# A change to a kernel

A Trainium2 kernel in Tile for eight cores. Each change is traced through the code before it is run; then its result is given, and at the end why.

## The inputs

From the reference program:

~~~python
kernel_name = 'mk_conv_attn_hybrid_d2_conv_nchw2048_r4_cdaf0f'
~~~

The reference program's inputs, by name, type and shape, before any split over the cores:

~~~text
x: bfloat16 [8, 512, 16, 16]
L0_conv_cfc_w: bfloat16 [512, 3]
L0_conv_bn_w: bfloat16 [512]
L0_conv_bn_b: bfloat16 [512]
L1_attn_w_q: bfloat16 [512, 512]
L1_attn_w_k: bfloat16 [512, 512]
L1_attn_w_v: bfloat16 [512, 512]
L1_attn_w_o: bfloat16 [512, 512]
L1_ffn_gate_w: bfloat16 [8, 512]
L1_ffn_wg: bfloat16 [8, 512, 256]
L1_ffn_wu: bfloat16 [8, 512, 256]
L1_ffn_wd: bfloat16 [8, 256, 512]
L1_ffn_sg: bfloat16 [512, 512]
L1_ffn_su: bfloat16 [512, 512]
L1_ffn_sd: bfloat16 [512, 512]
~~~

## The kernel

This version passes the check below.

~~~python
import numpy as np
import concourse.bass as bass
from concourse import mybir
F32 = mybir.dt.float32
BF16 = mybir.dt.bfloat16
ALU = mybir.AluOpType
ACT = mybir.ActivationFunctionType
AX = mybir.AxisListType
NT = 33
GRID = np.round(0.5 * np.sinh(np.linspace(-1, 1, NT + 1) * np.arcsinh(130.0)) * 64) / 64
SC = float(1.0 / np.sqrt(32.0) / 30.0)
BIG = 1e12
def input_shard_spec():
    return {"x": (("core_a", "core_b", "hbm"), None, None, None)}
def _const_table():
    w = np.diff(GRID)
    first = lambda a: np.concatenate([a[:1], np.diff(a), [0.0]])
    dT = np.concatenate([GRID[:1], np.diff(GRID)])
    dT[-1] = 0.0
    rows = np.concatenate([GRID, dT, first(NT / w)[: NT + 1], first(w / NT**3)[: NT + 1], np.arange(NT + 1)])
    rows = np.repeat(rows.reshape(1, -1), 128, 0)
    ph = np.repeat(np.array([[0.5, 0.5, 0.5, 0.5, -0.5]]), 128, 0)
    return np.concatenate([rows, ph], 1).astype(np.float32)
def kernel(tc, ins, outs):
    nc = tc.nc
    out = outs[0]
    tab = _const_table()
    NC_ = tab.shape[1]
    V, G, A, PE = nc.vector, nc.gpsimd, nc.scalar, nc.tensor
    with (
        tc.sbuf_pool(name="sb", bufs=1) as sb,
        tc.sbuf_pool(name="moe", bufs=4) as mp,
        tc.psum_pool(name="ps", bufs=1) as ps,
        tc.manual_schedule(
            engines={
                mybir.EngineType.PE,
                mybir.EngineType.Activation,
                mybir.EngineType.DVE,
                mybir.EngineType.Pool,
            }
        ),
    ):
        _cnt = [0]
        def T(shape, dt, name):
            return sb.tile(shape, dt, name=name)
        def PP(tag="a", bufs=4, dt=F32):
            _cnt[0] += 1
            n = 512 if dt == F32 else 1024
            return ps.tile([128, n], dt, name=f"p{tag}{_cnt[0]}", tag=tag, bufs=bufs)
        def GU(dt=F32):
            return PP("gu", 3, dt)
        xt = T([128, 4, 256], BF16, "xt")
        nc.sync.dma_start(out=xt[:], in_=ins["x"].rearrange("b (p k) h w -> p (b k) (h w)", k=4))
        ct = T([128, NC_], F32, "ct")
        nc.sync.dma_start(out=ct[:], in_=nc.inline_tensor(tab, name="ctab")[:, :])
        wnat = {}
        wna = [sb.tile([128, 2, 2048], BF16, name=f"wna{i}", tag=f"wn{i}") for i in range(2)]
        for n in ("q", "k", "v"):
            wnat[n] = wna["qkv".index(n) // 2][:, "qkv".index(n) % 2, :].rearrange("p (g i) -> p g i", g=4)
            nc.sync.dma_start(out=wnat[n], in_=ins["L1_attn_w_" + n].rearrange("(g p) i -> p g i", p=128))
        cw3 = T([128, 4, 3], BF16, "cw3")
        nc.sync.dma_start(out=cw3[:], in_=ins["L0_conv_cfc_w"].rearrange("(p k) j -> p k j", k=4))
        bnw = T([128, 4], BF16, "bnw")
        bnb = T([128, 4], BF16, "bnb")
        nc.sync.dma_start(out=bnw[:], in_=ins["L0_conv_bn_w"].rearrange("(p k) -> p k", k=4))
        nc.sync.dma_start(out=bnb[:], in_=ins["L0_conv_bn_b"].rearrange("(p k) -> p k", k=4))
        wnat["o"] = wna[1][:, 1, :].rearrange("p (g i) -> p g i", g=4)
        nc.sync.dma_start(out=wnat["o"], in_=ins["L1_attn_w_o"].rearrange("(p k) i -> p k i", k=4))
        gwn = T([8, 512], BF16, "gwn")
        nc.sync.dma_start(out=gwn[:], in_=ins["L1_ffn_gate_w"][:, :])
        sgu = {}
        for n in ("sg", "su"):
            sgu[n] = T([128, 4, 512], BF16, n)
            nc.sync.dma_start(out=sgu[n][:], in_=ins["L1_ffn_" + n].rearrange("(p k) i -> p k i", k=4))
        sd = T([128, 4, 512], BF16, "sd")
        nc.sync.dma_start(out=sd[:], in_=ins["L1_ffn_sd"].rearrange("(t p) h -> p t h", p=128))
        wg, wu, wd = [], [], []
        for e in range(8):
            wg.append(T([128, 4, 256], BF16, f"wg{e}"))
            wu.append(T([128, 4, 256], BF16, f"wu{e}"))
            wd.append(T([128, 2, 512], BF16, f"wd{e}"))
            nc.sync.dma_start(out=wg[e][:], in_=ins["L1_ffn_wg"][e].rearrange("(p k) i -> p k i", k=4))
            nc.sync.dma_start(out=wu[e][:], in_=ins["L1_ffn_wu"][e].rearrange("(p k) i -> p k i", k=4))
            nc.sync.dma_start(out=wd[e][:], in_=ins["L1_ffn_wd"][e].rearrange("(t p) h -> p t h", p=128))
        thr0, dT, dI, dW, iota = [ct[:, i * (NT + 1) : (i + 1) * (NT + 1)] for i in range(5)]
        pexp = ct[:, 5 * (NT + 1) : 5 * (NT + 1) + 5]
        mhalf = pexp[:, 4:5]
        warm = T([128, 1], F32, "warm")
        G.memset(warm[:], 0.0)
        A.activation(warm[:], warm[:], ACT.Tanh)
        onesb = T([128, 128], BF16, "onesb")
        G.memset(onesb[:], 1.0)
        identf = T([128, 128], F32, "identf")
        G.memset(identf[:], 1.0)
        G.affine_select(identf[:], identf[:], [[-1, 128]], ALU.is_equal, 0.0, base=0, channel_multiplier=1)
        ident = identf[:]
        bdt = T([128, 32, 4], F32, "bdt")
        G.memset(bdt[:], 1.0 / 4096.0)
        G.affine_select(bdt[:], bdt[:], [[-4, 32], [0, 4]], ALU.is_ge, 0.0, base=0, channel_multiplier=1)
        G.affine_select(bdt[:], bdt[:], [[4, 32], [0, 4]], ALU.is_ge, 0.0, base=3, channel_multiplier=-1)
        bd = bdt[:].rearrange("p a b -> p (a b)")
        identb = T([128, 128], BF16, "identb")
        G.tensor_copy(identb[:], ident)
        onesm = T([128, 128], BF16, "onesm")
        G.memset(onesm[:], 1.0 / 512.0)
        maskb = T([128, 128], BF16, "maskb")
        G.memset(maskb[:], 0.0)
        G.affine_select(maskb[:], maskb[:], [[-1, 128]], ALU.is_ge, -1e30, base=0, channel_multiplier=1)
        vaug = [T([128, 16, 33], BF16, f"va{i}") for i in range(2)]
        for i in range(2):
            G.memset(vaug[i][:, :, 32:33], 1.0)
        def dummy(n):
            d = PP("y", 1)
            for _ in range(n):
                PE.matmul(d[:, 0:128], lhsT=onesb[:], rhs=onesb[:], start=True, stop=True, skip_group_check=True)
        st = T([128, 2, 4], F32, "st")
        U01 = T([128, 2, 4], F32, "U01")
        U = T([128, 3, 4], F32, "U")
        junk = T([128, 256], BF16, "junk")
        for k in range(4):
            A.activation(junk[:], xt[:, k, :], ACT.Square, accum_out=st[:, 1, k : k + 1])
        V.tensor_reduce(out=st[:, 0, :], in_=xt[:], axis=AX.X, op=ALU.add)
        V.tensor_reduce(out=U01[:, 1, :], in_=xt[:], axis=AX.X, op=ALU.max)
        gst = PP()
        PE.matmul(gst[:, 0:8], lhsT=bd, rhs=st[:].rearrange("p a k -> p (a k)"), start=True, stop=True)
        pw = T([128, 5], F32, "pw")
        cv = T([128, 4], F32, "cv")
        V.scalar_tensor_tensor(cv[:], st[:, 0, :], -1.0 / 256.0, st[:, 0, :], ALU.mult, ALU.mult)
        V.tensor_scalar(U01[:, 0, :], st[:, 0, :], 1.0 / 256.0, None, ALU.mult)
        V.tensor_tensor(cv[:], st[:, 1, :], cv[:], ALU.add)
        gs = T([128, 2], F32, "gs")
        V.tensor_reduce(out=gs[:], in_=gst[:, 0:8].rearrange("p (a k) -> p a k", a=2), axis=AX.X, op=ALU.add)
        gm = gs[:, 0:1]
        ngm = T([128, 1], F32, "ngm")
        V.tensor_reduce(out=ngm[:], in_=gst[:, 0:4], axis=AX.X, op=ALU.add, negate=True)
        V.tensor_scalar(pw[:, 0:4], cv[:], 1.0 / 255.0, 0.0, ALU.mult, ALU.max)
        gv = T([128, 1], F32, "gv")
        V.scalar_tensor_tensor(gv[:], ngm[:], gm, gs[:, 1:2], ALU.mult, ALU.add)
        V.tensor_scalar(pw[:, 4:5], gv[:], 0.0, 1e-5, ALU.max, ALU.add)
        pr = T([128, 5], F32, "pr")
        G.tensor_tensor(pr[:], pw[:], pexp, ALU.pow)
        cstd = pr[:, 0:4]
        rstd = pr[:, 4:5]
        V.tensor_scalar(U[:, 0:2, :], U01[:], gm, rstd, ALU.subtract, ALU.mult)
        V.tensor_scalar(U[:, 2, :], cstd, rstd, None, ALU.mult)
        hr = T([128, 2], F32, "hr")
        G.tensor_scalar(hr[:, 0:1], rstd, 0.5, 0.0, ALU.mult, ALU.add)
        G.tensor_scalar(hr[:, 1:2], rstd, 0.5, 1.0, ALU.mult, ALU.add)
        cwb3 = T([128, 3, 4], F32, "cwb3")
        bns = T([128, 4], F32, "bns")
        G.tensor_scalar(bns[:], bnw[:], float(1.0 / np.sqrt(1.0 + 1e-5)), 0.0, ALU.mult, ALU.add)
        G.tensor_tensor(
            cwb3[:], cw3[:].rearrange("p k j -> p j k"), bns[:].unsqueeze(1).to_broadcast([128, 3, 4]), ALU.mult
        )
        gz = T([128, 4, 4], F32, "gz")
        G.tensor_copy(gz[:, 3, :], bnb[:])
        wT = {n: T([128, 4, 512], BF16, "wT" + n) for n in "qkv"}
        woT = T([128, 4, 512], BF16, "woT")
        wos = T([128, 4], F32, "wos")
        womb = T([128, 4], BF16, "womb")
        gateT = T([128, 4, 8], BF16, "gateT")
        def tr_qkv(n, kk):
            pt = GU(BF16)
            for k2 in range(2):
                for g in range(4):
                    PE.transpose(
                        pt[:, k2 * 512 + g * 128 : k2 * 512 + (g + 1) * 128],
                        wnat[n][:, g, kk * 2 + k2 :: 4],
                        identb[:],
                    )
            A.copy(wT[n][:, 2 * kk : 2 * kk + 2, :], pt[:])
        def tr_o(gg):
            pt = GU(BF16)
            for g2 in range(2):
                g = gg * 2 + g2
                for k in range(4):
                    PE.transpose(
                        pt[:, g2 * 512 + k * 128 : g2 * 512 + (k + 1) * 128],
                        wnat["o"][:, k, g * 128 : (g + 1) * 128],
                        identb[:],
                    )
                A.activation(
                    woT[:, g, :], pt[:, g2 * 512 : (g2 + 1) * 512], ACT.Identity, bias=wos[:, g : g + 1]
                )
        def tr_gate():
            pt = GU(BF16)
            for k in range(4):
                PE.transpose(pt[:, k * 8 : (k + 1) * 8], gwn[:, k::4], identb[0:8, 0:8])
            A.copy(gateT[:], pt[:, 0:32])
        def wo_mean():
            wp = PP()
            for g in range(4):
                for k in range(4):
                    PE.matmul(
                        wp[:, g : g + 1],
                        lhsT=wnat["o"][:, k, g * 128 : (g + 1) * 128],
                        rhs=onesm[:, 0:1],
                        start=k == 0,
                        stop=k == 3,
                    )
            A.activation(wos[:], wp[:, 0:4], ACT.Copy, scale=-1.0)
            A.copy(womb[:], wp[:, 0:4])
        tr_qkv("q", 0)
        tr_qkv("q", 1)
        tr_qkv("k", 0)
        fill = [
            [lambda: tr_qkv("k", 1)],
            [lambda: tr_qkv("v", 0)],
            [wo_mean, lambda: tr_qkv("v", 1)],
            [lambda: tr_o(0)],
        ]
        nd = [6, 8, 8, 2]
        Uf = U[:].rearrange("p j k -> p (j k)")
        v = Uf
        m = None
        for r in range(4):
            n0, n = (0, NT + 1) if r in (0, 3) else (1, NT)
            thr = (thr0 if r == 0 else iota)[:, n0 : n0 + n]
            cmpt = T([128, 12, n], BF16, f"cmpt{r}")
            V.tensor_tensor(
                cmpt[:],
                v.unsqueeze(2).to_broadcast([128, 12, n]),
                thr.unsqueeze(1).to_broadcast([128, 12, n]),
                ALU.is_le,
            )
            cnt = PP()
            for c in range(12):
                PE.matmul(cnt[:, 0:n], lhsT=onesb[:], rhs=cmpt[:, c, :], start=c == 0, stop=c == 11)
            for f in fill[r]:
                f()
            dummy(nd[r])
            mj = T([128, NT + 1], F32, f"mj{r}")
            vn = T([128, 12], F32, f"v{r}")
            if r == 0:
                ls = T([128, 3], F32, "ls")
                for i, tb in enumerate((dT, dI, dW)):
                    V.scalar_tensor_tensor(
                        mj[:], cnt[:, 0:n], 767.5, tb, ALU.is_lt, ALU.mult, accum_out=ls[:, i : i + 1]
                    )
                    if i == 1:
                        V.tensor_scalar(vn[:], v, ls[:, 0:1], ls[:, 1:2], ALU.subtract, ALU.mult)
                w3 = T([128, 1], F32, "w3")
                G.tensor_tensor(w3[:], ls[:, 2:3], ls[:, 2:3], ALU.mult)
                G.tensor_tensor(w3[:], w3[:], ls[:, 2:3], ALU.mult)
                cws = T([128, 3, 4], F32, "cws")
                G.tensor_scalar(cws[:], cwb3[:], w3[:], 0.0, ALU.mult, ALU.add)
                v = vn[:]
            else:
                m = T([128, 1], F32, f"m{r}")
                V.tensor_scalar(mj[:, 0:n], cnt[:, 0:n], 767.5, 0.0, ALU.is_lt, ALU.add, accum_out=m[:])
                if r < 3:
                    V.tensor_scalar(vn[:], v, m[:], float(NT), ALU.subtract, ALU.mult)
                    v = vn[:]
        ab = T([128, 2, 12], F32, "ab")
        V.tensor_scalar(ab[:, 0, :], v, m[:], -BIG, ALU.is_gt, ALU.mult)
        V.tensor_scalar(ab[:, 1, :], v, m[:], -BIG, ALU.is_le, ALU.mult)
        V.tensor_tensor(ab[:, 0, :], ab[:, 0, :], v, ALU.add)
        V.tensor_tensor(ab[:, 1, :], ab[:, 1, :], v, ALU.subtract)
        abm = T([128, 2], F32, "abm")
        V.tensor_reduce(out=abm[:], in_=ab[:], axis=AX.X, op=ALU.max)
        abp = PP()
        for i in range(2):
            PE.matmul(
                abp[:, i * 128 : (i + 1) * 128],
                lhsT=abm[:, i : i + 1].to_broadcast([128, 128]),
                rhs=ident,
                start=True,
                stop=True,
            )
        tr_o(1)
        tr_gate()
        dummy(24)
        sel = T([128, 1], F32, "sel")
        mk = T([128, NT + 1], F32, "mk")
        V.tensor_scalar(mk[:], cnt[:, 0 : NT + 1], 768.0, 0.0, ALU.is_equal, ALU.add, accum_out=sel[:])
        V.tensor_scalar(sel[:], sel[:], 1.0, -0.5, ALU.min, ALU.mult)
        AB = T([128, 2], F32, "AB")
        V.tensor_reduce(out=AB[:], in_=abp[:, 0:256].rearrange("p (a t) -> p a t", a=2), axis=AX.X, op=ALU.max)
        dab = T([128, 1], F32, "dab")
        V.tensor_scalar(dab[:], AB[:, 0:1], AB[:, 1:2], sel[:], ALU.add, ALU.mult)
        d1 = T([128, 3, 4], F32, "d1")
        V.tensor_scalar(d1[:], v.rearrange("p (j k) -> p j k", j=3), AB[:, 0:1], dab[:], ALU.subtract, ALU.subtract)
        d2 = T([128, 3, 4], F32, "d2")
        de = T([128, 3, 4], F32, "de")
        V.tensor_tensor(de[:], d1[:], cws[:], ALU.mult)
        V.tensor_tensor(d2[:], d1[:], d1[:], ALU.mult)
        V.tensor_tensor(gz[:, 0:3, :], d2[:], de[:], ALU.mult)
        z = T([128, 4], F32, "z")
        V.tensor_reduce(out=z[:], in_=gz[:].rearrange("p j k -> p k j"), axis=AX.X, op=ALU.add)
        th = T([128, 4], F32, "th")
        A.activation(th[:], z[:], ACT.Tanh, scale=0.5)
        avb = T([128, 2, 4], F32, "avb")
        av, bv = avb[:, 0, :], avb[:, 1, :]
        V.tensor_scalar(av, th[:], hr[:, 0:1], hr[:, 1:2], ALU.mult, ALU.add)
        V.tensor_scalar(bv, av, 1.0, ngm[:], ALU.subtract, ALU.mult)
        avh = T([128, 2, 4], BF16, "avh")
        V.tensor_scalar(avh[:], avb[:], 1.0 / 512.0, None, ALU.mult)
        t1f = [T([128, 4, 128], F32, f"t1f{i}") for i in range(2)]
        c1f = [T([128, 4, 128], F32, f"c1f{i}") for i in range(2)]
        msb = [T([128, 128], F32, f"msb{i}") for i in range(2)]
        cb1 = [[T([128, 2, 128], BF16, f"c1b{i}{h}") for h in range(2)] for i in range(2)]
        Ms = {}
        def t1_part(i, k, eng):
            sl = slice(i * 128, (i + 1) * 128)
            if eng == "V":
                V.tensor_scalar(
                    t1f[i][:, k, :], xt[:, k, sl], avb[:, 0, k : k + 1], avb[:, 1, k : k + 1], ALU.mult, ALU.add
                )
            else:
                A.activation(
                    t1f[i][:, k, :], xt[:, k, sl], ACT.Identity, scale=avb[:, 0, k : k + 1], bias=avb[:, 1, k : k + 1]
                )
        def mean1(i, tag, bufs):
            sl = slice(i * 128, (i + 1) * 128)
            M = PP(tag, bufs)
            Ms[i] = M
            for k in range(4):
                PE.matmul(
                    M[:, 0:128],
                    lhsT=avh[:, 0, k : k + 1].to_broadcast([128, 128]),
                    rhs=xt[:, k, sl],
                    start=k == 0,
                    stop=False,
                )
            for k in range(4):
                PE.matmul(
                    M[:, 0:128],
                    lhsT=avh[:, 1, k : k + 1].to_broadcast([128, 128]),
                    rhs=onesb[:],
                    start=False,
                    stop=k == 3,
                )
        def center1(i, h):
            V.tensor_tensor(
                cb1[i][h][:],
                t1f[i][:, 2 * h : 2 * h + 2, :],
                Ms[i][:, 0:128].unsqueeze(1).to_broadcast([128, 2, 128]),
                ALU.subtract,
            )
        def c1res(i):
            G.tensor_tensor(c1f[i][:], t1f[i][:], msb[i][:].unsqueeze(1).to_broadcast([128, 4, 128]), ALU.subtract)
        def dm(t, n):
            for _ in range(n):
                PE.matmul(t[:, 384:512], lhsT=onesb[:], rhs=onesb[:], start=True, stop=True, skip_group_check=True)
        sq1 = [T([128, 4, 128], BF16, f"sq1{i}") for i in range(2)]
        sq2 = [T([128, 4, 128], BF16, f"sq2{i}") for i in range(2)]
        rcs, rps, vps = {}, {}, {}
        def var_mm(key, sq, tag="a", bufs=4):
            vp = PP(tag, bufs)
            vps[key] = vp
            for k in range(4):
                PE.matmul(vp[:, 0:1], lhsT=sq[:, k, :], rhs=onesm[:, 0:1], start=k == 0, stop=k == 3)
        def var_pow(key):
            ve = T([128, 1], F32, f"ve{key}")
            V.tensor_scalar(ve[:], vps[key][:, 0:1], 1e-5, None, ALU.add)
            rc = T([128, 1], F32, f"rc{key}")
            G.tensor_tensor(rc[:], ve[:], mhalf, ALU.pow)
            rcs[key] = rc
        def row_mm(key, tag="a", bufs=4):
            rp = PP(tag, bufs)
            PE.matmul(rp[:, 0:128], lhsT=rcs[key][:].to_broadcast([128, 128]), rhs=ident, start=True, stop=True)
            rps[key] = rp
        qT = [T([128, 4, 128], BF16, f"qT{i}") for i in range(2)]
        kT = [T([128, 4, 128], BF16, f"kT{i}") for i in range(2)]
        rr = [T([128, 128], F32, f"rr{i}") for i in range(2)]
        pj = {}
        def proj(i, n, tag="a", bufs=4):
            pp = PP(tag, bufs)
            pj[n, i] = pp
            c = lambda k: cb1[i][k // 2][:, k % 2, :]
            if n == "v":
                for k in range(4):
                    PE.matmul(pp[:], lhsT=c(k), rhs=wT["v"][:, k, :], start=k == 0, stop=k == 3)
                return
            for k in range(4):
                for g in range(4):
                    PE.matmul(
                        pp[:, g * 128 : (g + 1) * 128],
                        lhsT=wT[n][:, k, g * 128 : (g + 1) * 128],
                        rhs=c(k),
                        start=k == 0 and g == 0,
                        stop=k == 3,
                        skip_group_check=True,
                    )
        def evac(i, n):
            if n == "v":
                A.activation(
                    vaug[i][:, :, 0:32], pj[n, i][:].rearrange("p (h d) -> p h d", h=16), ACT.Copy, scale=rcs[1, i][:]
                )
            else:
                V.tensor_tensor(
                    (qT if n == "q" else kT)[i][:],
                    pj[n, i][:].rearrange("p (g t) -> p g t", g=4),
                    rr[i][:].unsqueeze(1).to_broadcast([128, 4, 128]),
                    ALU.mult,
                )
        mx = [T([128, i + 1, 16], F32, f"mx{i}") for i in range(2)]
        tt = [sb.tile([128, i + 1, 16, 128], F32, name=f"tt{i}") for i in range(2)]
        tm = [T([128, 16], BF16, f"tm{i}") for i in range(2)]
        P = [T([128, i + 1, 16, 128], BF16, f"P{i}") for i in range(2)]
        bk = {}
        def st_mask(i, jj, tag="a", bufs=4):
            bk["st", i, i, jj] = PP(tag, bufs)
            PE.matmul(
                bk["st", i, i, jj][:],
                lhsT=identb[:],
                rhs=maskb[:].unsqueeze(1).to_broadcast([128, 4, 128]),
                start=True,
                stop=False,
                skip_group_check=True,
            )
        def st_mm(i, j, jjs, tag="a", bufs=4):
            for jj in jjs:
                if ("st", i, j, jj) not in bk:
                    bk["st", i, j, jj] = PP(tag, bufs)
            for g in range(4):
                for jj in jjs:
                    PE.matmul(
                        bk["st", i, j, jj][:, g * 128 : (g + 1) * 128],
                        lhsT=qT[i][32 * jj : 32 * jj + 32, g, :],
                        rhs=kT[j][32 * jj : 32 * jj + 32, g, :],
                        start=j != i,
                        stop=True,
                        skip_group_check=True,
                    )
        def st_max(i, j, jj):
            V.tensor_reduce(
                out=mx[i][:, j, 4 * jj : 4 * jj + 4],
                in_=bk["st", i, j, jj][:].rearrange("p (g t) -> p g t", g=4),
                axis=AX.X,
                op=ALU.max,
            )
        def ts_mm(i, j, jjs, tags):
            for jj, (tag, bufs) in zip(jjs, tags):
                bk["ts", i, j, jj] = PP(tag, bufs)
            for g in range(4):
                for jj in jjs:
                    PE.matmul(
                        bk["ts", i, j, jj][:, g * 128 : (g + 1) * 128],
                        lhsT=kT[j][32 * jj : 32 * jj + 32, g, :],
                        rhs=qT[i][32 * jj : 32 * jj + 32, g, :],
                        start=True,
                        stop=True,
                        skip_group_check=True,
                    )
        def ts_tanh(i, j, jj):
            A.activation(
                tt[i][:, j, 4 * jj : 4 * jj + 4, :],
                bk["ts", i, j, jj][:].rearrange("p (g t) -> p g t", g=4),
                ACT.Tanh,
                scale=SC,
            )
        def tmax(i, jjs):
            sl = slice(4 * jjs[0], 4 * jjs[-1] + 4)
            if i == 1:
                V.tensor_tensor(mx[1][:, 0, sl], mx[1][:, 0, sl], mx[1][:, 1, sl], ALU.max)
            A.activation(tm[i][:, sl], mx[i][:, 0, sl], ACT.Tanh, scale=SC)
        def bc_mm(i, jj):
            bc = PP()
            bk["bc", i, jj] = bc
            for g in range(4):
                PE.matmul(
                    bc[:, g * 128 : (g + 1) * 128],
                    lhsT=tm[i][:, 4 * jj + g : 4 * jj + g + 1].to_broadcast([128, 128]),
                    rhs=identb[:],
                    start=True,
                    stop=True,
                )
        def sub(i, jj):
            sl = tt[i][:, :, 4 * jj : 4 * jj + 4, :]
            V.tensor_tensor(
                sl,
                sl,
                bk["bc", i, jj][:].rearrange("p (g t) -> p g t", g=4).unsqueeze(1).to_broadcast([128, i + 1, 4, 128]),
                ALU.subtract,
            )
        def expo(i, jj):
            A.activation(
                P[i][:, :, 4 * jj : 4 * jj + 4, :], tt[i][:, :, 4 * jj : 4 * jj + 4, :], ACT.Exp, scale=30.0
            )
            dl = P[i][:, i, 4 * jj : 4 * jj + 4, :]
            G.affine_select(dl, dl, [[0, 4], [1, 128]], ALU.is_ge, 0.0, base=0, channel_multiplier=-1)
        an = [T([128, 4, 4, 32], BF16, f"an{i}") for i in range(2)]
        aT = [T([128, 4, 128], BF16, f"aT{i}") for i in range(2)]
        rs = [T([128, 16], F32, f"rs{i}") for i in range(2)]
        c2f = [T([128, 4, 128], F32, f"c2f{i}") for i in range(2)]
        tl = [T([128, 4, 128], BF16, f"tl{i}") for i in range(2)]
        def pv(i, b):
            O = PP()
            bk["O", i, b] = O
            O3 = O[:, 0:264].rearrange("p (h d) -> p h d", h=8)
            for h8 in range(8):
                hp = b * 8 + h8
                h = 4 * (hp % 4) + hp // 4
                for j in range(i + 1):
                    PE.matmul(O3[:, h8, :], lhsT=P[i][:, j, hp, :], rhs=vaug[j][:, h, :], start=j == 0, stop=j == i)
        def norm(i, b):
            O = bk["O", i, b]
            V.reciprocal(rs[i][:, 8 * b : 8 * b + 8], O[:, 0:264].rearrange("p (h d) -> p h d", h=8)[:, :, 32])
            V.tensor_tensor(
                an[i][:].rearrange("p g jj d -> p jj g d")[:, 2 * b : 2 * b + 2, :, :],
                O[:, 0:264].rearrange("p (jj g d) -> p jj g d", jj=2, g=4)[:, :, :, 0:32],
                rs[i][:, 8 * b : 8 * b + 8]
                .rearrange("p (jj g) -> p jj g", jj=2)
                .unsqueeze(3)
                .to_broadcast([128, 2, 4, 32]),
                ALU.mult,
            )
        def tra(i):
            pt = PP(dt=BF16)
            for g in range(4):
                PE.transpose(pt[:, g * 128 : (g + 1) * 128], an[i][:, g, :, :].rearrange("p jj d -> p (jj d)"), identb[:])
            A.copy(aT[i][:], pt[:, 0:512])
        def wo_mm(i):
            W = PP()
            bk["W", i] = W
            for k in range(4):
                for g in range(4):
                    PE.matmul(
                        W[:, k * 128 : (k + 1) * 128],
                        lhsT=woT[:, g, k * 128 : (k + 1) * 128],
                        rhs=aT[i][:, g, :],
                        start=g == 0,
                        stop=g == 3,
                    )
        def wr_mm(i):
            wr = PP()
            bk["wr", i] = wr
            for g in range(4):
                PE.matmul(
                    wr[:, 0:128],
                    lhsT=womb[:, g : g + 1].to_broadcast([128, 128]),
                    rhs=aT[i][:, g, :],
                    start=g == 0,
                    stop=g == 3,
                )
        def center2(i, h):
            sl = slice(2 * h, 2 * h + 2)
            V.tensor_tensor(
                c2f[i][:, sl, :],
                bk["W", i][:, h * 256 : (h + 1) * 256].rearrange("p (k t) -> p k t", k=2),
                c1f[i][:, sl, :],
                ALU.add,
            )
            A.activation(sq2[i][:, sl, :], c2f[i][:, sl, :], ACT.Square)
        def scale2(i, h):
            sl = slice(2 * h, 2 * h + 2)
            V.tensor_tensor(
                tl[i][:, sl, :],
                c2f[i][:, sl, :],
                rps[2, i][:, 0:128].unsqueeze(1).to_broadcast([128, 2, 128]),
                ALU.mult,
            )
        c2b = [T([128, 4, 128], BF16, f"c2b{i}") for i in range(2)]
        c2l = [T([128, 4, 128], BF16, f"c2l{i}") for i in range(2)]
        cw = [T([128, 8], BF16, f"cw{i}") for i in range(2)]
        cwb = [T([128, 8, 128], BF16, f"cwb{i}") for i in range(2)]
        x2 = [T([128, 4, 128], F32, f"x2{i}") for i in range(2)]
        mr = [T([128, 128], F32, f"mr{i}") for i in range(2)]
        def split2(i):
            A.copy(c2b[i][:], c2f[i][:])
            G.tensor_tensor(c2l[i][:], c2f[i][:], c2b[i][:], ALU.subtract)
        def logits_mm(i):
            lgp = PP()
            bk["lg", i] = lgp
            for n, t in enumerate((c2b[i], c2l[i])):
                for k in range(4):
                    PE.matmul(
                        lgp[:, 0:8], lhsT=t[:, k, :], rhs=gateT[:, k, :], start=n + k == 0, stop=n == 1 and k == 3
                    )
        rt = {}
        def route_a(i):
            l = T([128, 8], F32, f"lg{i}")
            V.tensor_scalar(l[:], bk["lg", i][:, 0:8], rcs[2, i][:], None, ALU.mult)
            m8 = T([128, 8], F32, f"m8{i}")
            V.max(out=m8[:], in_=l[:])
            nm = T([128, 1], F32, f"nm{i}")
            V.tensor_scalar(nm[:], m8[:, 0:1], -1.0, None, ALU.mult)
            ex = T([128, 8], F32, f"ex{i}")
            A.activation(ex[:], l[:], ACT.Exp, bias=nm[:])
            rt[i] = (l, m8, ex)
        def route_b(i):
            l, m8, ex = rt[i]
            em = T([128, 8], F32, f"em{i}")
            es = T([128, 1], F32, f"es{i}")
            V.scalar_tensor_tensor(em[:], l[:], m8[:, 1:2], ex[:], ALU.is_ge, ALU.mult, accum_out=es[:])
            er = T([128, 1], F32, f"er{i}")
            V.reciprocal(er[:], es[:])
            V.tensor_scalar(cw[i][:], em[:], er[:], 0.5, ALU.mult, ALU.mult)
        def cwb_mm(i, h):
            cp = PP()
            for e in range(4):
                PE.matmul(
                    cp[:, e * 128 : (e + 1) * 128],
                    lhsT=cw[i][:, 4 * h + e : 4 * h + e + 1].to_broadcast([128, 128]),
                    rhs=identb[:],
                    start=True,
                    stop=True,
                )
            A.copy(cwb[i][:, 4 * h : 4 * h + 4, :], cp[:])
        def resid2(i):
            V.tensor_tensor(mr[i][:], bk["wr", i][:, 0:128], msb[i][:], ALU.add)
            G.tensor_tensor(x2[i][:], c2f[i][:], mr[i][:].unsqueeze(1).to_broadcast([128, 4, 128]), ALU.add)
        mine0 = T([128, 4, 128], BF16, "mine0")
        mine1 = [T([128, 128], BF16, f"mine1{k}") for k in range(4)]
        every0 = sb.tile([128, 8, 512], BF16, name="every0", tag="wn0")
        every1t = sb.tile([128, 4, 8, 128], BF16, name="every1", tag="wn1")
        every1 = [every1t[:, k, :, :] for k in range(4)]
        GW = [
            (
                lambda k, it, s=s: sgu["sg"][:, k, (2 * s + it) * 128 : (2 * s + it + 1) * 128],
                lambda k, it, s=s: sgu["su"][:, k, (2 * s + it) * 128 : (2 * s + it + 1) * 128],
                lambda it, k, s=s: sd[:, 2 * s + it, k::4],
                None,
            )
            for s in range(2)
        ] + [
            (
                lambda k, it, e=e: wg[e][:, k, it * 128 : (it + 1) * 128],
                lambda k, it, e=e: wu[e][:, k, it * 128 : (it + 1) * 128],
                lambda it, k, e=e: wd[e][:, it, k::4],
                e,
            )
            for e in range(8)
        ]
        gus, hs = {}, {}
        def up(i, e):
            gw, uw, _, _ = GW[e]
            gu = GU()
            gus[i, e] = gu
            for half, w in enumerate((gw, uw)):
                for it in range(2):
                    for k in range(4):
                        PE.matmul(
                            gu[:, (half * 2 + it) * 128 : (half * 2 + it + 1) * 128],
                            lhsT=w(k, it),
                            rhs=tl[i][:, k, :],
                            start=k == 0,
                            stop=k == 3,
                        )
        aas = {}
        def act_a(i, e):
            gu = gus[i, e]
            th_ = mp.tile([128, 256], BF16, name="th_", bufs=3)
            A.activation(th_[:], gu[:, 0:256], ACT.Tanh, scale=0.5)
            a_ = mp.tile([128, 256], BF16, name="a_", bufs=3)
            V.scalar_tensor_tensor(a_[:], th_[:], 1.0, gu[:, 0:256], ALU.add, ALU.mult)
            aas[i, e] = a_
        def act_b(i, e):
            gu = gus[i, e]
            a_ = aas[i, e]
            ce = GW[e][3]
            h_ = mp.tile([128, 2, 128], BF16, name="h_", bufs=11)
            if ce is None:
                V.scalar_tensor_tensor(h_[:], a_[:], 0.5, gu[:, 256:512], ALU.mult, ALU.mult)
            else:
                b_ = mp.tile([128, 2, 128], BF16, name="b_", bufs=3)
                if i == 0 and 2 <= e <= 5:
                    u_ = mp.tile([128, 256], BF16, name="u_", bufs=2)
                    A.copy(u_[:], gu[:, 256:512])
                    G.tensor_tensor(b_[:], a_[:], u_[:], ALU.mult)
                else:
                    V.tensor_tensor(b_[:], a_[:], gu[:, 256:512], ALU.mult)
                G.tensor_tensor(h_[:], b_[:], cwb[i][:, ce, :].unsqueeze(1).to_broadcast([128, 2, 128]), ALU.mult)
            hs[i, e] = h_
        def send0():
            with tc.collective(replica_groups=[list(range(8))], shared_outs=[every0[:]], sems=1) as cc:
                (recv,) = cc.sems
                cc.remote_dma_broadcast_einops(
                    every0[:], mine0[:].rearrange("p k t -> p (k t)"), remote_sem=recv, repeat="R p f -> S p R f"
                )
                cc.wait_inc(recv, 16, acquire=[every0[:]])
            ov = out.rearrange("r (p k) h w -> p r k (h w)", k=4)
            for k in range(4):
                nc.sync.dma_start(out=ov[:, :, k, 0:128], in_=every0[:, :, k * 128 : (k + 1) * 128])
        E_ = mybir.EngineType
        Y4 = [("y", 1), ("gu", 3), ("gu", 3), ("gu", 3)]
        t1_part(0, 0, "V")
        t1_part(0, 1, "A")
        t1_part(0, 2, "V")
        t1_part(0, 3, "A")
        mean1(0, "y", 1)
        center1(0, 0)
        center1(0, 1)
        for h in range(2):
            A.activation(sq1[0][:, 2 * h : 2 * h + 2, :], cb1[0][h][:], ACT.Square)
        A.copy(msb[0][:], Ms[0][:, 0:128])
        proj(0, "q")
        var_mm((1, 0), sq1[0])
        mean1(1, "y", 1)
        proj(0, "k")
        for k in range(4):
            t1_part(1, k, "V" if k < 2 else "A")
        var_pow((1, 0))
        center1(1, 0)
        center1(1, 1)
        row_mm((1, 0))
        A.copy(rr[0][:], rps[1, 0][:, 0:128])
        A.copy(msb[1][:], Ms[1][:, 0:128])
        proj(0, "v", "gu", 3)
        evac(0, "q")
        evac(0, "k")
        for jj in range(4):
            st_mask(0, jj)
        evac(0, "v")
        c1res(0)
        st_mm(0, 0, range(4))
        ts_mm(0, 0, range(4), [("gu", 3)] * 3 + [("y", 1)])
        for jj in range(4):
            st_max(0, 0, jj)
            ts_tanh(0, 0, jj)
            tmax(0, [jj])
        for h in range(2):
            A.activation(sq1[1][:, 2 * h : 2 * h + 2, :], cb1[1][h][:], ACT.Square)
        proj(1, "q", "gu", 3)
        bc_mm(0, 0)
        bc_mm(0, 1)
        bc_mm(0, 2)
        sub(0, 0)
        expo(0, 0)
        sub(0, 1)
        var_mm((1, 1), sq1[1], "gu", 3)
        bc_mm(0, 3)
        expo(0, 1)
        proj(1, "k", "gu", 3)
        sub(0, 2)
        var_pow((1, 1))
        expo(0, 2)
        sub(0, 3)
        expo(0, 3)
        row_mm((1, 1), "y", 1)
        pv(0, 0)
        dm(bk["O", 0, 0], 4)
        A.copy(rr[1][:], rps[1, 1][:, 0:128])
        norm(0, 0)
        evac(1, "q")
        pv(0, 1)
        norm(0, 1)
        proj(1, "v", "gu", 3)
        tra(0)
        evac(1, "k")
        evac(1, "v")
        dm(bk["O", 0, 1], 6)
        wo_mm(0)
        ts_mm(1, 0, range(4), Y4)
        ts_tanh(1, 0, 0)
        st_mm(1, 0, [0, 1])
        center2(0, 0)
        center2(0, 1)
        ts_tanh(1, 0, 1)
        st_max(1, 0, 0)
        var_mm((2, 0), sq2[0])
        dm(vps[2, 0], 8)
        var_pow((2, 0))
        st_max(1, 0, 1)
        ts_tanh(1, 0, 2)
        ts_tanh(1, 0, 3)
        split2(0)
        row_mm((2, 0))
        wr_mm(0)
        ts_mm(1, 1, range(4), Y4)
        scale2(0, 0)
        scale2(0, 1)
        for jj in range(4):
            ts_tanh(1, 1, jj)
        st_mm(1, 0, [2, 3])
        st_max(1, 0, 2)
        st_max(1, 0, 3)
        c1res(1)
        Y = PP("y", 1)
        def down0(e):
            for it in range(2):
                for k in range(4):
                    PE.matmul(
                        Y[:, k * 128 : (k + 1) * 128],
                        lhsT=GW[e][2](it, k),
                        rhs=hs[0, e][:, it, :],
                        start=e == 0 and it == 0 and k == 0,
                        stop=False,
                        skip_group_check=True,
                    )
        def stp(jj):
            st_mask(1, jj[0])
            st_mask(1, jj[1])
            st_mm(1, 1, jj)
            st_max(1, 1, jj[0])
            st_max(1, 1, jj[1])
        L = lambda f, *a: (lambda: f(*a))
        mid = {
            0: [L(stp, [0, 1])],
            1: [L(stp, [2, 3])],
            2: [L(tmax, 1, [0, 1, 2, 3]), L(bc_mm, 1, 0), L(sub, 1, 0)],
            3: [L(bc_mm, 1, 1), L(sub, 1, 1)],
            4: [L(bc_mm, 1, 2), L(sub, 1, 2)],
            5: [L(bc_mm, 1, 3), L(sub, 1, 3)],
            7: [L(norm, 1, 0)],
            8: [L(norm, 1, 1)],
        }
        end = {
            0: [L(logits_mm, 0), L(route_a, 0)],
            1: [L(route_b, 0)],
            2: [L(cwb_mm, 0, 0), L(cwb_mm, 0, 1)],
            3: [L(expo, 1, 0), L(down0, 0)],
            4: [L(expo, 1, 1), L(down0, 1)],
            5: [L(expo, 1, 2), L(down0, 2)],
            6: [L(expo, 1, 3), L(resid2, 0), L(down0, 3), L(pv, 1, 0)],
            7: [L(down0, 4), L(pv, 1, 1)],
            8: [L(down0, 5)],
            9: [L(tra, 1), L(down0, 6), L(wo_mm, 1), L(center2, 1, 0), L(center2, 1, 1), L(wr_mm, 1), L(down0, 7)],
            10: [
                L(var_mm, (2, 1), sq2[1]),
                L(var_pow, (2, 1)),
                L(split2, 1),
                L(down0, 8),
                L(row_mm, (2, 1)),
                L(scale2, 1, 0),
                L(scale2, 1, 1),
                L(down0, 9),
            ],
        }
        for s_ in range(11):
            if s_ < 10:
                up(0, s_)
            if 1 <= s_ <= 10:
                act_a(0, s_ - 1)
            for f in mid.get(s_, []):
                f()
            if 1 <= s_ <= 10:
                act_b(0, s_ - 1)
            for f in end.get(s_, []):
                f()
        V.tensor_tensor(mine0[:], Y[:].rearrange("p (k t) -> p k t", k=4), x2[0][:], ALU.add)
        tail1 = {
            1: [L(logits_mm, 1), L(route_a, 1)],
            2: [L(route_b, 1)],
            5: [L(resid2, 1)],
        }
        send0()
        for s_ in range(11):
            if s_ < 10:
                up(1, s_)
            if s_ >= 1:
                act_a(1, s_ - 1)
                if s_ == 3:
                    cwb_mm(1, 0)
                    cwb_mm(1, 1)
                act_b(1, s_ - 1)
            for f in tail1.get(s_, []):
                f()
        Yk = [PP("y", 1) if k == 0 else PP() for k in range(4)]
        def down1(k, es):
            for e in es:
                for it in range(2):
                    PE.matmul(
                        Yk[k][:, 0:128],
                        lhsT=GW[e][2](it, k),
                        rhs=hs[1, e][:, it, :],
                        start=e == 0 and it == 0,
                        stop=e == 9 and it == 1,
                        skip_group_check=True,
                    )
        def fin(k):
            V.tensor_tensor(mine1[k][:], Yk[k][:, 0:128], x2[1][:, k, :], ALU.add)
        down1(0, range(9))
        down1(1, range(5))
        down1(0, [9])
        fin(0)
        down1(1, range(5, 10))
        fin(1)
        down1(2, range(10))
        fin(2)
        down1(3, range(10))
        fin(3)
        ov = out.rearrange("r (p k) h w -> p r k (h w)", k=4)
        with tc.collective(replica_groups=[list(range(8))], shared_outs=[every1t[:]], sems=4) as cc:
            for k in range(4):
                cc.remote_dma_broadcast_einops(
                    every1[k], mine1[k][:], remote_sem=cc.sems[k], repeat="R p f -> S p R f"
                )
            for k in range(4):
                cc.wait_inc(cc.sems[k], 16, acquire=[every1[k]])
        for k in range(4):
            (nc.sync, nc.scalar)[k % 2].dma_start(out=ov[:, :, k, 128:256], in_=every1[k])
~~~

## The check

Each version is built for the chip and then run in the instruction-level simulator with its race detector on. The run must end, and the outputs must be finite and agree with the reference within bounds. A version can fail by a data race, a semaphore race, a deadlock, NaN or inf, wrong values, a read of memory that it has not written, or a refusal by the build. The simulator fills memory that was never written with NaN and refuses most reads of bytes that still belong to an earlier tile. Tile gives a tile its slot at its first write; tiles of one tag take their slots in the order in which the code first writes them, while other ready work may be reordered; a deadlock over slots is found when the kernel is built. The race detector takes semaphore waits and drains, with what follows from them, as order. Queue order serves between TensorE's matmuls and transposes, except in the row-tile case below; on another engine it does not order a compute instruction's write after an earlier compute instruction's read, whatever the distance. It also counts as data races, when nothing orders them, two engines on one PSUM bank and 32-partition quadrant, reads included; two matmuls from different row tiles of one tiling mode into one bank and quadrant; and two Pool instructions in which different Q7 cores both read or both write the same 16 partitions, the cores being counted from each operand's start partition. A wait on an engine's compute instruction covers its earlier compute instructions. Most reads of SBUF or PSUM bytes last written under another tensor's name are refused, padding included.

## Change 1, to the kernel above

~~~diff
--- before.py
+++ after.py
@@ -179,6 +179,8 @@
                         wnat["o"][:, k, g * 128 : (g + 1) * 128],
                         identb[:],
                     )
+            for g2 in range(2):
+                g = gg * 2 + g2
                 A.activation(
                     woT[:, g, :], pt[:, g2 * 512 : (g2 + 1) * 512], ACT.Identity, bias=wos[:, g : g + 1]
                 )
@@ -269,7 +271,7 @@
             )
         tr_o(1)
         tr_gate()
-        dummy(24)
+        dummy(26)
         sel = T([128, 1], F32, "sel")
         mk = T([128, NT + 1], F32, "mk")
         V.tensor_scalar(mk[:], cnt[:, 0 : NT + 1], 768.0, 0.0, ALU.is_equal, ALU.add, accum_out=sel[:])
@@ -655,7 +657,7 @@
                 V.scalar_tensor_tensor(h_[:], a_[:], 0.5, gu[:, 256:512], ALU.mult, ALU.mult)
             else:
                 b_ = mp.tile([128, 2, 128], BF16, name="b_", bufs=3)
-                if i == 0 and 2 <= e <= 5:
+                if i == 0 and 2 <= e <= 4:
                     u_ = mp.tile([128, 256], BF16, name="u_", bufs=2)
                     A.copy(u_[:], gu[:, 256:512])
                     G.tensor_tensor(b_[:], a_[:], u_[:], ALU.mult)
@@ -679,7 +681,7 @@
         t1_part(0, 1, "A")
         t1_part(0, 2, "V")
         t1_part(0, 3, "A")
-        mean1(0, "y", 1)
+        mean1(0, "a", 4)
         center1(0, 0)
         center1(0, 1)
         for h in range(2):
@@ -697,7 +699,10 @@
         row_mm((1, 0))
         A.copy(rr[0][:], rps[1, 0][:, 0:128])
         A.copy(msb[1][:], Ms[1][:, 0:128])
+        for h in range(2):
+            A.activation(sq1[1][:, 2 * h : 2 * h + 2, :], cb1[1][h][:], ACT.Square)
         proj(0, "v", "gu", 3)
+        var_mm((1, 1), sq1[1], "gu", 3)
         evac(0, "q")
         evac(0, "k")
         for jj in range(4):
@@ -706,64 +711,60 @@
         c1res(0)
         st_mm(0, 0, range(4))
         ts_mm(0, 0, range(4), [("gu", 3)] * 3 + [("y", 1)])
+        var_pow((1, 1))
         for jj in range(4):
             st_max(0, 0, jj)
             ts_tanh(0, 0, jj)
             tmax(0, [jj])
-        for h in range(2):
-            A.activation(sq1[1][:, 2 * h : 2 * h + 2, :], cb1[1][h][:], ACT.Square)
         proj(1, "q", "gu", 3)
         bc_mm(0, 0)
         bc_mm(0, 1)
         bc_mm(0, 2)
+        row_mm((1, 1), "y", 1)
         sub(0, 0)
         expo(0, 0)
+        bc_mm(0, 3)
         sub(0, 1)
-        var_mm((1, 1), sq1[1], "gu", 3)
-        bc_mm(0, 3)
+        A.copy(rr[1][:], rps[1, 1][:, 0:128])
         expo(0, 1)
         proj(1, "k", "gu", 3)
         sub(0, 2)
-        var_pow((1, 1))
         expo(0, 2)
         sub(0, 3)
         expo(0, 3)
-        row_mm((1, 1), "y", 1)
+        evac(1, "q")
         pv(0, 0)
-        dm(bk["O", 0, 0], 4)
-        A.copy(rr[1][:], rps[1, 1][:, 0:128])
+        dm(bk["st", 0, 0, 0], 6)
         norm(0, 0)
-        evac(1, "q")
         pv(0, 1)
         norm(0, 1)
         proj(1, "v", "gu", 3)
         tra(0)
         evac(1, "k")
         evac(1, "v")
-        dm(bk["O", 0, 1], 6)
+        for jj in (0, 1):
+            st_mm(1, 0, [jj])
         wo_mm(0)
+        st_max(1, 0, 0)
         ts_mm(1, 0, range(4), Y4)
-        ts_tanh(1, 0, 0)
-        st_mm(1, 0, [0, 1])
+        dm(bk["O", 0, 1], 8)
         center2(0, 0)
         center2(0, 1)
+        ts_tanh(1, 0, 0)
+        st_max(1, 0, 1)
+        var_mm((2, 0), sq2[0])
+        dm(bk["O", 0, 1], 14)
+        var_pow((2, 0))
         ts_tanh(1, 0, 1)
-        st_max(1, 0, 0)
-        var_mm((2, 0), sq2[0])
-        dm(vps[2, 0], 8)
-        var_pow((2, 0))
-        st_max(1, 0, 1)
         ts_tanh(1, 0, 2)
+        split2(0)
         ts_tanh(1, 0, 3)
-        split2(0)
         row_mm((2, 0))
-        wr_mm(0)
-        ts_mm(1, 1, range(4), Y4)
         scale2(0, 0)
         scale2(0, 1)
-        for jj in range(4):
-            ts_tanh(1, 1, jj)
+        wr_mm(0)
         st_mm(1, 0, [2, 3])
+        dm(bk["O", 0, 1], 8)
         st_max(1, 0, 2)
         st_max(1, 0, 3)
         c1res(1)
@@ -779,42 +780,44 @@
                         stop=False,
                         skip_group_check=True,
                     )
-        def stp(jj):
-            st_mask(1, jj[0])
-            st_mask(1, jj[1])
-            st_mm(1, 1, jj)
-            st_max(1, 1, jj[0])
-            st_max(1, 1, jj[1])
+        def st11(jj):
+            st_mask(1, jj)
+            st_mm(1, 1, [jj])
+        def sub2(jj):
+            bc_mm(1, jj)
+            sub(1, jj)
         L = lambda f, *a: (lambda: f(*a))
+        A2 = [("a", 4)] * 4
         mid = {
-            0: [L(stp, [0, 1])],
-            1: [L(stp, [2, 3])],
-            2: [L(tmax, 1, [0, 1, 2, 3]), L(bc_mm, 1, 0), L(sub, 1, 0)],
-            3: [L(bc_mm, 1, 1), L(sub, 1, 1)],
-            4: [L(bc_mm, 1, 2), L(sub, 1, 2)],
-            5: [L(bc_mm, 1, 3), L(sub, 1, 3)],
-            7: [L(norm, 1, 0)],
-            8: [L(norm, 1, 1)],
+            0: [L(st11, 0), L(st11, 1), L(st11, 2), L(st11, 3)] + [L(st_max, 1, 1, j) for j in range(4)],
+            1: [L(ts_mm, 1, 1, [0, 1], A2), L(ts_tanh, 1, 1, 0), L(ts_tanh, 1, 1, 1)],
+            2: [L(tmax, 1, [0, 1, 2, 3]), L(sub2, 0), L(ts_mm, 1, 1, [2, 3], A2)],
+            3: [L(sub2, 1), L(ts_tanh, 1, 1, 2), L(sub2, 2)],
+            4: [L(sub2, 3)],
+            7: [L(norm, 1, 1)],
         }
         end = {
-            0: [L(logits_mm, 0), L(route_a, 0)],
-            1: [L(route_b, 0)],
-            2: [L(cwb_mm, 0, 0), L(cwb_mm, 0, 1)],
-            3: [L(expo, 1, 0), L(down0, 0)],
-            4: [L(expo, 1, 1), L(down0, 1)],
-            5: [L(expo, 1, 2), L(down0, 2)],
-            6: [L(expo, 1, 3), L(resid2, 0), L(down0, 3), L(pv, 1, 0)],
-            7: [L(down0, 4), L(pv, 1, 1)],
-            8: [L(down0, 5)],
-            9: [L(tra, 1), L(down0, 6), L(wo_mm, 1), L(center2, 1, 0), L(center2, 1, 1), L(wr_mm, 1), L(down0, 7)],
-            10: [
+            1: [L(logits_mm, 0), L(route_a, 0)],
+            2: [L(route_b, 0), L(expo, 1, 0), L(ts_tanh, 1, 1, 3)],
+            3: [L(cwb_mm, 0, 0), L(cwb_mm, 0, 1), L(expo, 1, 1), L(down0, 0)],
+            4: [L(expo, 1, 2), L(expo, 1, 3), L(down0, 1)],
+            5: [L(resid2, 0), L(down0, 2), L(pv, 1, 0), L(norm, 1, 0)],
+            6: [L(down0, 3), L(pv, 1, 1)],
+            7: [L(down0, 4)],
+            8: [L(tra, 1), L(down0, 5), L(wo_mm, 1), L(center2, 1, 0), L(center2, 1, 1)],
+            9: [
                 L(var_mm, (2, 1), sq2[1]),
                 L(var_pow, (2, 1)),
+                L(down0, 6),
+                L(wr_mm, 1),
+                L(down0, 7),
+            ],
+            10: [
                 L(split2, 1),
-                L(down0, 8),
                 L(row_mm, (2, 1)),
                 L(scale2, 1, 0),
                 L(scale2, 1, 1),
+                L(down0, 8),
                 L(down0, 9),
             ],
         }
~~~

### Trace

**Step 1. The hunks, in order.**
- `tr_o`: the two `A.activation` evacuations move behind both groups of transposes; one gu tile, `woT`, `wos`.
- `dummy(26)`: two more matmuls on tag y.
- `2 <= e <= 4`: e=5 takes the V path and no `u_`.
- `mean1(0, "a", 4)`: `Ms[0]` moves from y to a.
- `sq1[1]`, `var_mm((1, 1))` and `var_pow((1, 1))` move ahead (gu, `sq1[1]`, `ve`, `rc`).
- `row_mm((1, 1), "y", 1)`, `bc_mm(0, 3)`, the `rr[1]` copy and `evac(1, "q")` move ahead.
- The `dm` calls aim at `bk["st", 0, 0, 0]` and `bk["O", 0, 1]`, with new counts.
- `st_mm(1, 0, ...)` is split, and `ts_mm(1, 1, ...)` moves into `mid` on tag a.
- `mid` and `end` are rewritten: `st11`, `sub2`, `A2`, routing, `cwb_mm`, `expo`, `pv`, `norm`, the tail of half 1.

**Step 2. `tr_o` and the dummies.** Does the evacuation still see its own g? The added loop recomputes `g = gg * 2 + g2`, so g2=0,1 read columns 0:512 and 512:1024 into `woT[:, g, :]`. The bias `wos` is written by `wo_mean`, called in `fill[2]`, before `tr_o(0)` in `fill[3]`. Closed. `dummy(26)` rewrites one region that nothing reads.

**Step 3. `Ms[0]` on tag a.** Are four slots enough? Order on a: M0, q0, var10, k0, row10, st0 to st3. The first four fill the tag. row10 takes M0's slot after `A.copy(msb[0][:], ...)`, or var10's after `var_pow((1, 0))`; both come earlier in the code and neither needs row10. The masks follow `evac(0, "q")`, `evac(0, "k")` and the `rr[0]` copy. Closed. `mean1(1, "y", 1)` now finds y held only by finished dummies.

**Step 4. gu around `var_mm((1, 1), ..., "gu", 3)`.** Order: v0, var11, ts0, ts1, ts2. ts1 and ts2 between them need v0 released by `evac(0, "v")` on A and var11 released by `var_pow((1, 1))`, which the code prints after `ts_mm`. Can V reach it? The V work ahead is the two evacuations, which need q0, k0 and `rr[0]`, none behind ts2. So V gets there while PE waits. The squares that feed var11 come before it on A and need only `center1(1, h)`. No cycle.

**Step 5. `dm(bk["st", 0, 0, 0], 6)`.** This holds st0 until after `pv(0, 0)`. Left for bc0, bc1, bc2 are the slots of st1 to st3, freed by `st_max`. bc3 needs `sub(0, 0)`, O00 needs `sub(0, 1)`; both depend on earlier bc tiles only. With slots taken from the free pool, three suffice. The dummies overwrite columns 384:512 after `st_max(0, 0, 0)` has read them; Tile orders that write after the read. `row_mm((1, 1), "y", 1)` takes y after `ts_tanh(0, 0, 3)`, which stands earlier on A.

**Step 6. `dm(bk["O", 0, 1], ...)`.** O01 is held through st102 and st103. Remaining three: tra0, st100, st101; W0 takes tra0's slot after the `aT` copy or an older free one. var20 gets st100's after `st_max(1, 0, 0)`, row20 gets var20's or W0's, and wr0 another. Then O01, row20, wr0, st102 are live, and st103 takes row20's slot after `scale2(0, 1)`, printed earlier. The last `dm` then frees O01. It fits.

**Step 7. The s_ loop, trips 0 to 2.** s_=0: wr0 stays until `resid2(0)`, so three slots serve four `st11`. st11(3) needs `st_max(1, 1, 0)`, printed later but on V and dependent on st11(0) alone; V is free to run it. s_=1: ts110, ts111, wr0, then lg0: four. s_=2: `sub2(0)` reads `tt[1]` for jj=0, both j, written by `ts_tanh(1, 0, 0)` and `ts_tanh(1, 1, 0)`. Then ts112 and ts113 join wr0 and bc10: four. `A2` has four entries against two jjs; `zip` stops at two. `ts_tanh(1, 1, 3)` comes in `end[2]`, before `sub2(3)` at s_=4.

**Step 8. Trip 3, the routing weights.** `route_b(0)` moved from `end[1]` to `end[2]`, and `cwb_mm(0, 0)`, `cwb_mm(0, 1)` from `end[2]` to `end[3]`. Who reads `cwb[0]` first? The loop prints `act_b(0, s_ - 1)` before `end.get(s_, [])`. At s_=1 and 2 it handles e=0 and 1, where `GW[e][3]` is None. GW has two shared entries (`for s in range(2)`) and then e=0..7, so GW[2] carries `ce = 0`. At s_=3 the call is `act_b(0, 2)`: `G.tensor_tensor(h_[:], b_[:], cwb[i][:, ce, :]...` reads `cwb[0][:, 0, :]`.

Does anything write it earlier? The only writer is `A.copy(cwb[i][:, 4 * h : 4 * h + 4, :], cp[:])` in `cwb_mm`. `mid[3]` holds `sub2`, `ts_tanh` and `sub2`, no `cwb_mm`. `end[0]` is gone, `end[1]` holds logits, `end[2]` holds `route_b`, `expo`, `ts_tanh`. So the read precedes every write of `cwb[0]`. Could Tile still put the copy first? It follows dependencies in traced order: the copy traced later is a write after this read, so it is ordered behind it. In the passing order the copy stood in `end[2]`, one trip earlier than this reader; the move removes exactly that trip.

**Step 9. The remaining places, briefly.** e=3 at s_=4 comes after `end[3]`, so only e=2 is hit. In half 1 the loop calls `cwb_mm` at `s_ == 3` before `act_b`, which is right. `pv(1, 0)` at `end[5]` follows all four `expo`; `norm(1, 1)` in `mid[7]` follows `pv(1, 1)` in `end[6]`; `tra(1)` at `end[8]` follows both. `var_mm((2, 1))` follows `center2(1, 1)`, and `scale2(1, 1)` precedes `up(1, 0)`. `resid2(0)` in `end[5]` releases wr0 well before `wr_mm(1)`.

**Step 10. Weighing.** Slots, banks and orders elsewhere close. The one fault is certain on every schedule: the Pool multiply of expert slot 2 of half 0 reads `cwb[0][:, 0, :]` before its first write. The tile has no written bytes there and, by the first-write rule, no slot yet. A refused read of unwritten memory is forecast; NaN flowing from `h_` through `down0(2)` is the weaker alternative.

Verdict before the run: it reads memory that it has not written, or goes out of bounds (chance of passing: 3 in 100).

### Result

The version read memory that it had not written, or went out of bounds.

~~~text
concourse.bass_interp.WorkerFailure: Worker process crashed during simulation: 1 (exit code 1), 2 (exit code 1), 3 (exit code 1), 4 (exit code 1), 5 (exit code 1), 6 (exit code 1), 7 (exit code 1), 8 (exit code 1)
Worker 1 raised RuntimeError: Attempt to read data for sbuf tensor cwb0_573 (id: 145) accessed memory that's uninitialized
(The other workers' errors are in this exception's `raised`, and on stderr.)
~~~

## Trying a fix

Step 8 found this fault: the message's cwb0 is `cwb[0]`, read by `act_b(0, 2)` in trip 3 before `end[3]` calls `cwb_mm`. Both calls must precede that reader and follow `route_b(0)`. The end of `end[2]` meets both and follows the release of the `ts` slot.

~~~diff
--- before.py
+++ after.py
@@ -799,6 +799,6 @@
         end = {
             1: [L(logits_mm, 0), L(route_a, 0)],
-            2: [L(route_b, 0), L(expo, 1, 0), L(ts_tanh, 1, 1, 3)],
-            3: [L(cwb_mm, 0, 0), L(cwb_mm, 0, 1), L(expo, 1, 1), L(down0, 0)],
+            2: [L(route_b, 0), L(expo, 1, 0), L(ts_tanh, 1, 1, 3), L(cwb_mm, 0, 0), L(cwb_mm, 0, 1)],
+            3: [L(expo, 1, 1), L(down0, 0)],
             4: [L(expo, 1, 2), L(expo, 1, 3), L(down0, 1)],
             5: [L(resid2, 0), L(down0, 2), L(pv, 1, 0), L(norm, 1, 0)],
~~~

Both halves of `cwb[0]` are now written before `act_b(0, 2)`. The risk is tag a: wr0, bc10, ts112 and ts113 fill it. The first `cp` can take bc10's slot after `sub(1, 0)`, the second ts113's after `ts_tanh(1, 1, 3)`, both printed earlier. The `cp` copies free slots for bc11 and bc12. A second fault hidden behind the crash, in the many moved dummies or slots, remains possible but none was found. Chance of passing: 88 in 100.

The patched version passed the check.

The run confirms that placing both `cwb_mm` calls before trip 3 removes the refused read, and that tag a's slots suffice in this build; the patched version was not run on a chip. The try's sentence that both calls must precede that reader is too strict: `cwb_mm(0, 0)` alone writes `cwb[0][:, 0:4, :]`, which the reader needs. `cwb_mm(0, 1)` writes entries 4 to 7, first read by `act_b(0, 6)` in trip 7, so by the code it could have stayed in `end[3]`. The patch cures the fault: the multiply now depends on the copy, as it did before the change. It gives up the calls' move to `end[3]`: they now follow `route_b(0)` in one list, without `up(0, 3)` between. The other hunks passed together, none tested alone. No other place needs mending.

## Why change 1 failed

The rule that decides is the check's: most reads of memory that no earlier instruction has written are refused, the Pool multiply's read of `cwb[0]` here among them. Tile keeps dependencies in code order, so a copy that stands later in the code cannot be put ahead of the read. Before the change the position of `cwb_mm(0, 0)` in `end[2]` alone protected the reader in the next trip.

A chip would be harmed too, though not run: by the code the multiply would use whatever bytes lie there, and `down0(2)` adds the product into `Y`.

The trace in hindsight. Step 8 decided it, and it holds: it counted the two shared entries of `GW` and found no `cwb_mm` call before the reader. Step 10 left NaN through `down0(2)` as the weaker alternative; the run shows that the read itself was refused. Step 5 leans on an assumption about the builder, "With slots taken from the free pool". The patched version keeps those tiles and passes, so the slot doubts of steps 3 to 7 are settled for this build, though not each argument for them. Step 9's "only e=2 is hit" agrees with the code: index 3 is handled at s_=4, after `end[3]`. No second fault showed.

To carry over. When a producer moves between the `mid` and `end` lists of a staged loop, find the first trip whose body reads its result and check whether that list runs before or after the reader within the trip. Count index offsets such as leading entries with no weight.
